# A change to a kernel

A Trainium2 kernel in Tile for eight cores. Each change is traced through the code before it is run; then its result is given, and at the end why.

## The inputs

From the reference program:

~~~python
kernel_name = 'mk_seq_postln_d1_jaxref_r4_5dc73c'
_drawn_inputs = setup_float32
def setup_float32(seed: int=0):
    np.random.seed(seed)
    _w = jnp.asarray
    def _L0_attn_setup():
        import jax, jax.numpy as jnp
        import numpy as np
        B, L, D = (8, 1024, 256)
        key = jax.random.key(0)
        k1, k2, k3, k4, k5 = jax.random.split(key, 5)
        s = 1.0 / np.sqrt(D)
        return {'x': jax.random.normal(k1, (B, L, D), dtype=jnp.float32), 'Wg': jax.random.uniform(k2, (1, D), dtype=jnp.float32, minval=-s, maxval=s), 'bg': jax.random.uniform(k3, (1,), dtype=jnp.float32, minval=-s, maxval=s), 'Wout': jax.random.uniform(k4, (D, D), dtype=jnp.float32, minval=-s, maxval=s), 'bout': jax.random.uniform(k5, (D,), dtype=jnp.float32, minval=-s, maxval=s)}
    _L0_attn_in = _L0_attn_setup()
    def _L0_ffn_setup():
        import jax, jax.numpy as jnp
        import numpy as np
        DIM = 256
        def _reference_tuple_inner(x, W_r, W_k, W_v, mu_r, mu_k):
            B, T, C = x.shape
            x_prev = jnp.concatenate([jnp.zeros((B, 1, C), x.dtype), x[:, :-1, :]], axis=1)
            xr = mu_r * x + (1.0 - mu_r) * x_prev
            xk = mu_k * x + (1.0 - mu_k) * x_prev
            r = jax.nn.sigmoid(jnp.einsum('btc,dc->btd', xr, W_r))
            k = jnp.einsum('btc,dc->btd', xk, W_k)
            k_act = jnp.square(jax.nn.relu(k))
            out = r * jnp.einsum('btc,dc->btd', k_act, W_v)
            new_state = x[:, -1, :]
            return (out, new_state)
        key = jax.random.key(0)
        ks = jax.random.split(key, 6)
        B, T, C = (8, 512, DIM)
        x = jax.random.normal(ks[0], (B, T, C), dtype=jnp.float32)
        s = 1.0 / np.sqrt(C)
        W_r = jax.random.uniform(ks[1], (C, C), jnp.float32, -s, s)
        W_k = jax.random.uniform(ks[2], (C, C), jnp.float32, -s, s)
        W_v = jax.random.uniform(ks[3], (C, C), jnp.float32, -s, s)
        mu_r = jax.random.uniform(ks[4], (C,), jnp.float32)
        mu_k = jax.random.uniform(ks[5], (C,), jnp.float32)
        return {'x': x, 'W_r': W_r, 'W_k': W_k, 'W_v': W_v, 'mu_r': mu_r, 'mu_k': mu_k}
    _L0_ffn_in = _L0_ffn_setup()
    _d = {'L0_attn_x': _L0_attn_in['x'], 'L0_attn_Wg': _L0_attn_in['Wg'], 'L0_attn_bg': _L0_attn_in['bg'], 'L0_attn_Wout': _L0_attn_in['Wout'], 'L0_attn_bout': _L0_attn_in['bout'], 'L0_ffn_W_r': _L0_ffn_in['W_r'], 'L0_ffn_W_k': _L0_ffn_in['W_k'], 'L0_ffn_W_v': _L0_ffn_in['W_v'], 'L0_ffn_mu_r': _L0_ffn_in['mu_r'], 'L0_ffn_mu_k': _L0_ffn_in['mu_k']}
    _x0 = _d['L0_attn_x']
    _d['L0_attn_x'] = jax.random.normal(jax.random.fold_in(jax.random.key(0), 1), (2, 2048, 256), dtype=_x0.dtype)
    del _x0
    return _d
def setup_float32(seed=0):
    import zlib
    import numpy as np
    out = dict(_drawn_inputs(seed))
    spreads = {}
    factors = {'L0_ffn_W_r': 3.084, 'L0_ffn_mu_r': 6.452}
    for name, (base, spread) in spreads.items():
        noise = np.random.default_rng([zlib.crc32(name.encode()), seed]).standard_normal(out[name].shape)
        drawn = base * np.exp(spread * noise) if base else spread * noise
        out[name] = jnp.asarray(drawn.astype(out[name].dtype))
    for name, factor in factors.items():
        out[name] = (out[name] * factor).astype(out[name].dtype)
    return out
def setup_inputs():
    return {k: jnp.asarray(v).astype(jnp.bfloat16) for k, v in setup_float32(0).items()}
~~~

## The kernel

This version passes the check below.

~~~python
from contextlib import ExitStack
from concourse import bass, mybir
from concourse.libnrt import (
    PhysicalAddress,
    get_dma_mask_from_physical,
    logical_to_physical_core_id,
)
from concourse.masks import make_identity
BF = mybir.dt.bfloat16
F32 = mybir.dt.float32
ACT = mybir.ActivationFunctionType
OP = mybir.AluOpType
POOL = mybir.EngineType.Pool
SP = mybir.EngineType.SP
NODE = 128
P = 128
T = 512
C = 256
NT = 4
EPS = 1e-5
N_WARM = 4
def input_shard_spec():
    return {"L0_attn_x": ("core_a", ("core_b", "hbm"), None)}
def _phys(node_id_4):
    return [logical_to_physical_core_id(lg, node_id_4, trn_type="TRN2") for lg in range(NODE)]
def _mask(src, dst, taken, n):
    free = get_dma_mask_from_physical(src, dst) & ~taken
    es = [e for e in range(16) if free >> e & 1][:n]
    assert len(es) == n
    return sum(1 << e for e in es)
def kernel(tc, ins, outs):
    nc = tc.nc
    x = ins["L0_attn_x"]
    out = outs[0]
    n_arms = NODE if _phys(0) == _phys(1) else 4 * NODE
    H = T // 2
    with ExitStack() as es:
        cst = es.enter_context(tc.sbuf_pool(name="cst", bufs=1))
        sb = es.enter_context(tc.sbuf_pool(name="sb", bufs=1))
        wk = es.enter_context(tc.sbuf_pool(name="wk", bufs=8))
        psy = es.enter_context(tc.psum_pool(name="psy", bufs=1))
        ps = es.enter_context(tc.psum_pool(name="ps", bufs=3))
        es.enter_context(
            tc.manual_schedule(
                engines={
                    mybir.EngineType.PE,
                    mybir.EngineType.Activation,
                    mybir.EngineType.DVE,
                    mybir.EngineType.Pool,
                }
            )
        )
        def bank(shape, dt, name, at="r"):
            if at == "r":
                return ps.tile(shape, dt, name=name, tag="r")
            return psy.tile(shape, dt, name=name, tag=at)
        rcvE = sb.tile([3, C], BF, name="rcvE")
        rcvP = sb.tile([3, 2], F32, name="rcvP")
        rcvX = sb.tile([1, C], BF, name="rcvX")
        dumE = sb.tile([1, 3, C], BF, name="dumE")
        dumP = sb.tile([3, 2], F32, name="dumP")
        dumX = sb.tile([1, C], BF, name="dumX")
        gat = [sb.tile([P, 8, C], BF, name=f"gat{j}") for j in range(NT)]
        o = [sb.tile([P, C], BF, name=f"o{j}") for j in range(NT)]
        xn = sb.tile([P, NT, C], BF, name="xn")
        xv = x[0].rearrange("(j p) c -> p j c", p=P)
        for i in range(2):
            nc.sync.dma_start(out=xn[:, 2 * i : 2 * i + 2, :], in_=xv[:, 2 * i : 2 * i + 2, :])
        wg = cst.tile([P, 2], BF, name="wg")
        bg = cst.tile([P, 1], BF, name="bg")
        wnat = {}
        mus = {}
        def load_w(k):
            w = cst.tile([P, 2, C], BF, name="n_" + k)
            nc.sync.dma_start(out=w[:], in_=ins[k].rearrange("(h p) c -> p h c", p=P))
            wnat[k] = w
        def load_mu(k):
            m = cst.tile([P, 2], BF, name="b_" + k)
            nc.sync.dma_start(out=m[:], in_=ins[k].rearrange("(h p) -> p h", p=P))
            mus[k] = m
        load_w("L0_attn_Wout")
        load_w("L0_ffn_W_k")
        bout = cst.tile([1, C], BF, name="bout")
        nc.sync.dma_start(out=bout[:], in_=ins["L0_attn_bout"][None, :])
        load_mu("L0_ffn_mu_k")
        load_mu("L0_ffn_mu_r")
        load_w("L0_ffn_W_r")
        load_w("L0_ffn_W_v")
        warm = cst.tile([P, T], BF, name="warm")
        nc.vector.memset(warm[:], 0.0)
        scr = cst.tile([P, 1], F32, name="scr")
        nc.scalar.activation(scr[:], warm[:, 0:1], ACT.Sigmoid)
        nc.gpsimd.dma_start(out=wg[:], in_=ins["L0_attn_Wg"][0].rearrange("(h p) -> p h", p=P))
        nc.gpsimd.dma_start(out=bg[:], in_=ins["L0_attn_bg"][None, :].broadcast_to([P, 1]))
        imp = cst.tile([P, H], BF, name="imp")
        nc.vector.memset(imp[:, P:H], 0.0)
        make_identity(nc, imp[:, 0:P])
        ident = imp[:, 0:P]
        nc.vector.memset(rcvE[:], 0.0)
        nc.vector.memset(rcvP[:], 1.0)
        nc.vector.memset(rcvX[:], 0.0)
        ones = cst.tile([1, P], BF, name="ones")
        nc.vector.memset(ones[:], 1.0)
        mhalf = cst.tile([P, 2], F32, name="mhalf")
        nc.vector.memset(mhalf[:], -0.5)
        wps = bank([P, T], F32, "wps", "w")
        def warm_pe(t, n, w=T):
            for _ in range(n):
                nc.tensor.matmul(t[:, 0:w], warm[:, 0:P], warm[:, 0:w], start=True, stop=True)
        warm_pe(wps, N_WARM)
        with tc.collective(
            replica_groups=[list(range(8))],
            shared_outs=[t[:] for t in (rcvE, rcvP, rcvX, dumE, dumP, dumX, *gat)],
            sems=3 + NT,
        ) as cc:
            semE, semP, semX = cc.sems[0:3]
            semG = cc.sems[3:]
            def arms(engines):
                for arm in tc.SwitchCoreId(engines, n=n_arms):
                    phys = _phys(arm.node_id_4 & 1)
                    r = arm.logical % 8
                    yield phys, arm.logical - r, r
            def send(phys, src, dst, out_ap, in_ap, sem, mask):
                pa = PhysicalAddress.from_phys(phys[dst])
                cc.remote_dma(out_ap, in_ap, remote_sem=sem, pid=pa.pnc, routing_id=pa.rid, dma_engine_mask=mask)
            xT = sb.tile([P, 2, T], BF, name="xT")
            wgb = cst.tile([P, 2, P], BF, name="wgb")
            fbg = cst.tile([P, 2], F32, name="fbg")
            for h in range(2):
                nc.gpsimd.tensor_copy(wgb[:, h, :], wg[:, h : h + 1].broadcast_to([P, P]))
            nc.gpsimd.tensor_scalar(fbg[:, 1:2], bg[:], -1.0, None, OP.mult)
            nc.gpsimd.tensor_copy(fbg[:, 0:1], bg[:])
            for t in range(2):
                for h in range(2):
                    pt = bank([P, H], BF, f"pt{t}{h}", f"y{2 * t + h}")
                    for i in range(2):
                        nc.tensor.transpose(pt[:, i * P : (i + 1) * P], xn[:, 2 * t + i, h * P : (h + 1) * P], ident)
                    cp = nc.scalar.copy if h == 0 else nc.vector.tensor_copy
                    cp(xT[:, h, t * H : (t + 1) * H], pt[:])
            def w_transpose(k, at="r"):
                pt = bank([P, 2, C], BF, "wpt" + k, at)
                for i in range(2):
                    for q in range(2):
                        nc.tensor.transpose(pt[:, i, q * P : (q + 1) * P], wnat[k][:, q, i * P : (i + 1) * P], ident)
                return pt
            wop = w_transpose("L0_attn_Wout")
            woT = cst.tile([P, 2, C], BF, name="woT")
            nc.vector.tensor_copy(woT[:], wop[:])
            a = sb.tile([P, T], F32, name="a")
            g = sb.tile([P, NT], F32, name="g")
            def gate(t):
                z = bank([P, H], F32, f"z{t}")
                for h in range(2):
                    nc.tensor.matmul(z[:], wgb[:, h, :], xT[:, h, t * H : (t + 1) * H], start=h == 0, stop=h == 1)
                nc.scalar.activation(a[:, t * H : (t + 1) * H], z[:], ACT.Sigmoid, bias=fbg[:, 1:2], scale=-1.0)
            gate(0)
            zc = bank([P, NT], F32, "zc", "w")
            for j in range(NT):
                for h in range(2):
                    nc.tensor.matmul(
                        zc[:, j : j + 1], xT[:, h, j * P : (j + 1) * P], wg[:, h : h + 1], start=h == 0, stop=h == 1
                    )
            nc.scalar.activation(g[:], zc[:], ACT.Sigmoid, bias=fbg[:, 0:1])
            gate(1)
            A = [sb.tile([P, H if j % 2 == 0 else P], BF, name=f"A{j}") for j in range(NT)]
            for j in range(NT):
                lo = j * P
                n = A[j].shape[1]
                nc.vector.tensor_tensor_scan(A[j][:], a[:, lo : lo + n], imp[:, 0:n], 0.0, OP.mult, OP.add)
            xw = sb.tile([P, NT, C], BF, name="xw")
            for j in range(NT):
                xp = bank([P, C], F32, f"xp{j}", "r" if j < 3 else "w")
                for h in range(2):
                    nc.tensor.matmul(xp[:], xT[:, h, j * P : (j + 1) * P], woT[:, h, :], start=h == 0, stop=h == 1)
                nc.scalar.mul(xw[:, j, :], xp[:], g[:, j : j + 1])
            y = [bank([P, C], F32, f"y{j}", f"y{j}") for j in range(NT)]
            def acc(j, lhsT, rhs, start=False):
                nc.tensor.matmul(y[j][:], lhsT, rhs, start=start, stop=True, skip_group_check=True)
            def dec(i, j):
                off = (j - i) * P
                return A[i][:, off : off + P]
            sc = sb.tile([1, 2, 3], BF, name="sc")
            nc.gpsimd.tensor_copy(sc[:, 0, :], a[0:1, 0:1].broadcast_to([1, 3]))
            pa = sb.tile([1, 1], F32, name="pa")
            nc.gpsimd.tensor_tensor(pa[:], a[0:1, 0:1], a[0:1, H : H + 1], OP.mult)
            nc.gpsimd.tensor_tensor(
                sc[:, 1, :], pa[:].broadcast_to([1, 3]), A[0][0:1, H - 1 : H].broadcast_to([1, 3]), OP.mult
            )
            m12 = {}
            for mk in ("L0_ffn_mu_k", "L0_ffn_mu_r"):
                mc = cst.tile([P, 2], F32, name="mc_" + mk)
                md = cst.tile([P, 2], F32, name="md_" + mk)
                nc.gpsimd.tensor_copy(mc[:], mus[mk][:])
                nc.gpsimd.tensor_scalar(md[:], mc[:], -1.0, 1.0, OP.mult, OP.add)
                m12[mk] = (mc, md)
            def resid(j):
                acc(j, ident, xn[:, j, :], start=True)
            ewA = bank([1, C], F32, "ewA")
            nc.tensor.matmul(ewA[:], A[0][:, H - 1 : H], xw[:, 0, :], start=True, stop=False)
            resid(0)
            resid(1)
            nc.tensor.matmul(ewA[:], A[1][:, P - 1 : P], xw[:, 1, :], start=False, stop=True)
            payA = sb.tile([1, C], BF, name="payA")
            nc.vector.tensor_scalar(payA[:], ewA[:], a[0:1, H : H + 1], None, OP.mult)
            bc = bank([3, T], F32, "bc")
            nc.tensor.matmul(bc[:, 0:H], sc[:, 0, :], A[0][0:1, :], start=True, stop=True)
            nc.tensor.matmul(bc[:, H:T], sc[:, 1, :], A[2][0:1, :], start=True, stop=True)
            pp = sb.tile([3, 1], F32, name="pp")
            nc.vector.tensor_copy(pp[:], bc[:, T - 1 : T])
            ew = bank([1, C], F32, "ew")
            nc.tensor.matmul(ew[:], A[2][:, H - 1 : H], xw[:, 2, :], start=True, stop=False)
            nc.tensor.matmul(ew[:], A[3][:, P - 1 : P], xw[:, 3, :], start=False, stop=False)
            wkp = w_transpose("L0_ffn_W_k", "w")
            nc.tensor.matmul(ew[:], A[2][0:1, H - 1 : H], payA[:], start=False, stop=True)
            payE = sb.tile([1, C], BF, name="payE")
            nc.scalar.copy(payE[:], ew[:])
            wrp = w_transpose("L0_ffn_W_r")
            resid(2)
            resid(3)
            for j in (0, 1):
                for i in range(0, j + 1):
                    acc(j, dec(i, j), xw[:, i, :])
            for phys, base, r in arms([POOL]):
                s, me = r % 4, base + r
                b4 = base + r - s
                taken = 0
                for d in (1, 2):
                    dst = b4 + (s + d) % 4
                    m = _mask(phys[me], phys[dst], taken, 1)
                    taken |= m
                    tgt = rcvP if s + d < 4 else dumP
                    if d == 1:
                        send(phys, me, dst, tgt[1:3, 0:1], pp[0:2, :], semP, m)
                    else:
                        send(phys, me, dst, tgt[2:3, 1:2], pp[0:1, :], semP, m)
                for d in (1, 2, 3):
                    dst = b4 + (s + d) % 4
                    m = _mask(phys[me], phys[dst], taken, 1)
                    taken |= m
                    tgt = rcvE[d - 1 : d, :] if s + d < 4 else dumE[0:1, d - 1, :]
                    send(phys, me, dst, tgt, payE[:], semE, m)
            for j in (2, 3):
                for i in range(2, j + 1):
                    acc(j, dec(i, j), xw[:, i, :])
            for j in (2, 3):
                acc(j, A[2][0:1, (j - 2) * P : (j - 1) * P], payA[:])
            for j in range(NT):
                acc(j, ones[:], bout[:])
            wk1 = cst.tile([P, 2, C], BF, name="wk1")
            wk2 = cst.tile([P, 2, C], BF, name="wk2")
            wr1 = cst.tile([P, 2, C], BF, name="wr1")
            wr2 = cst.tile([P, 2, C], BF, name="wr2")
            wvT = cst.tile([P, 2, C], BF, name="wvT")
            for m, w in enumerate((wk1, wk2)):
                for i in range(2):
                    nc.vector.tensor_scalar(w[:, i, :], wkp[:, i, :], m12["L0_ffn_mu_k"][m][:, i : i + 1], None, OP.mult)
            for m, w in enumerate((wr1, wr2)):
                for i in range(2):
                    nc.scalar.mul(w[:, i, :], wrp[:, i, :], m12["L0_ffn_mu_r"][m][:, i : i + 1])
            wvp = w_transpose("L0_ffn_W_v", "w")
            nc.scalar.copy(wvT[:], wvp[:])
            cc.wait_inc(semP, 2, acquire=[rcvP[:], dumP[:]])
            cAc = sb.tile([3, T], BF, name="cAc")
            nc.vector.tensor_scalar(cAc[:], bc[:], rcvP[:, 0:1], rcvP[:, 1:2], OP.mult, OP.mult)
            cc.wait_inc(semE, 3, acquire=[rcvE[:], dumE[:]])
            L = (0, 1, 3, 2)
            for j in L:
                acc(j, cAc[:, j * P : (j + 1) * P], rcvE[:])
            wps2 = bank([P, T], F32, "wps2")
            warm_pe(wps2, 9)
            x1 = sb.tile([P, NT, C], BF, name="x1")
            x1T = sb.tile([P, 2, T + 2], BF, name="x1T")
            st1 = {}
            def stats1(j0, j1):
                mv = wk.tile([P, 2, 2], F32, name="mv1")
                sts = []
                for j in (j0, j1):
                    st = wk.tile([P, 6], F32, name="st")
                    nc.vector.bn_stats(st[:], y[j][:])
                    sts.append(st)
                for n, st in enumerate(sts):
                    nc.vector.bn_aggr(mv[:, n, :], st[:])
                ve = wk.tile([P, 2], F32, name="ve1")
                nc.vector.tensor_scalar(ve[:], mv[:, :, 1], EPS, None, OP.add)
                rs = wk.tile([P, 2], F32, name="rs1")
                nc.gpsimd.tensor_tensor(rs[:], ve[:], mhalf[:], OP.pow)
                mn = wk.tile([P, 1], F32, name="mn1")
                nc.vector.tensor_scalar(mn[:], mv[:, 1, 0:1], -1.0, None, OP.mult)
                nm = wk.tile([P, 1], F32, name="nm1")
                nc.gpsimd.tensor_tensor(nm[:], mn[:], rs[:, 1:2], OP.mult)
                for n, j in enumerate((j0, j1)):
                    st1[j] = (mv[:, n, 0:1], rs[:, n : n + 1], nm[:])
            def norm1(j, act=False):
                m, rs, nm = st1[j]
                if act:
                    nc.scalar.activation(x1[:, j, :], y[j][:], ACT.Identity, bias=nm, scale=rs)
                else:
                    nc.vector.tensor_scalar(x1[:, j, :], y[j][:], m, rs, OP.subtract, OP.mult)
            def tr1(j, cp):
                pt = bank([P, 2, P], BF, "x1pt")
                for h in range(2):
                    nc.tensor.transpose(pt[:, h, :], x1[:, j, h * P : (h + 1) * P], ident)
                cp(x1T[:, :, 2 + j * P : 2 + (j + 1) * P], pt[:])
            def send_x():
                for phys, base, r in arms([POOL]):
                    s, me = r % 4, base + r
                    dst = base + r - s + (s + 1) % 4
                    tgt = rcvX if s < 3 else dumX
                    send(phys, me, dst, tgt[:], x1[P - 1 : P, 3, :], semX, _mask(phys[me], phys[dst], 0, 1))
            def halo():
                cc.wait_inc(semX, 1, acquire=[rcvX[:], dumX[:]])
                hp = bank([P, 2], F32, "hp")
                for h in range(2):
                    nc.tensor.matmul(hp[:, h : h + 1], rcvX[:, h * P : (h + 1) * P], ones[:, 0:1], start=True, stop=True)
                nc.scalar.copy(x1T[:, :, 1:2], hp[:])
            kps, rps, kas, rgs, vps, st2, y2s = {}, {}, {}, {}, {}, {}, {}
            where = {0: ("y0", "y1"), 1: ("y3", "y2"), 2: ("r", "r"), 3: ("y3", "y2")}
            def mm_k(j, parts=(0, 1), kr=(0, 1)):
                srcs = [[x1T[:, h, 2 - p + j * P : 2 - p + (j + 1) * P] for h in range(2)] for p in range(2)]
                if 0 in parts and 0 in kr:
                    kps[j] = bank([P, 2, P], F32, "kp", where[j][0])
                    rps[j] = bank([P, C], F32, "rp", where[j][1])
                def mm(out_, lhsT, rhs, first):
                    nc.tensor.matmul(out_, lhsT, rhs, start=first, stop=True, skip_group_check=True)
                for p in parts if 0 in kr else ():
                    for q in range(2):
                        for h in range(2):
                            w = (wk1, wk2)[p]
                            mm(kps[j][:, q, :], w[:, h, q * P : (q + 1) * P], srcs[p][h], p == 0 and q == 0 and h == 0)
                for p in parts if 1 in kr else ():
                    for h in range(2):
                        mm(rps[j][:], srcs[p][h], (wr1, wr2)[p][:, h, :], p == 0 and h == 0)
            def act_k(j):
                kr = wk.tile([P, 2, P], BF, name="kr")
                ka = wk.tile([P, 2, P], BF, name="ka")
                nc.scalar.activation(kr[:], kps[j][:], ACT.Relu)
                nc.scalar.activation(ka[:], kr[:], ACT.Square)
                kas[j] = ka
            def act_r(j):
                rg = wk.tile([P, C], F32, name="rg")
                nc.scalar.activation(rg[:], rps[j][:], ACT.Sigmoid)
                rgs[j] = rg
            def mm_v(j):
                vp = bank([P, C], F32, "vp", "w" if j in (1, 3) else "r")
                for q in range(2):
                    nc.tensor.matmul(vp[:], kas[j][:, q, :], wvT[:, q, :], start=q == 0, stop=q == 1)
                vps[j] = vp
            def dve_y(j, last=False):
                rv = wk.tile([P, C], BF, name="rv")
                nc.vector.tensor_tensor(rv[:], vps[j][:], rgs[j][:], OP.mult)
                y2 = wk.tile([P, C], BF, name="y2")
                nc.vector.tensor_tensor(y2[:], rv[:], x1[:, j, :], OP.add)
                y2s[j] = y2
                st = wk.tile([P, 6], F32, name="st")
                mv = wk.tile([P, 2], F32, name="mv")
                ve = wk.tile([P, 1], F32, name="ve")
                rs = wk.tile([P, 1], F32, name="rs")
                nc.vector.bn_stats(st[:], y2[:])
                nc.vector.bn_aggr(mv[:], st[:])
                (nc.vector if last else nc.gpsimd).tensor_scalar(ve[:], mv[:, 1:2], EPS, None, OP.add)
                nc.gpsimd.tensor_tensor(rs[:], ve[:], mhalf[:, 0:1], OP.pow)
                nm = None
                if not last:
                    nm = wk.tile([P, 1], F32, name="nm")
                    nc.gpsimd.tensor_tensor(ve[:], mv[:, 0:1], rs[:], OP.mult)
                    nc.gpsimd.tensor_scalar(nm[:], ve[:], -1.0, None, OP.mult)
                st2[j] = (mv, rs, nm)
            def norm2(j):
                mv, rs, nm = st2[j]
                if nm is None:
                    nc.vector.tensor_scalar(o[j][:], y2s[j][:], mv[:, 0:1], rs[:], OP.subtract, OP.mult)
                else:
                    nc.scalar.activation(o[j][:], y2s[j][:], ACT.Identity, bias=nm[:], scale=rs[:])
            incs = {}
            def send_o(j):
                incs[j] = cc.remote_dma_broadcast_einops(
                    gat[j][:], o[j][:], remote_sem=semG[j], repeat="R p f -> S p R f"
                )
            ca, cv = nc.scalar.copy, nc.vector.tensor_copy
            stats1(0, 1)
            stats1(3, 2)
            norm1(0)
            norm1(1, True)
            tr1(0, ca)
            warm_pe(wps2, 2)
            tr1(1, ca)
            norm1(3)
            send_x()
            mm_k(0, (0,))
            norm1(2, True)
            tr1(3, cv)
            mm_k(1, kr=(0,))
            tr1(2, cv)
            mm_k(1, kr=(1,))
            act_k(1)
            act_r(1)
            mm_k(2)
            mm_v(1)
            act_k(2)
            act_r(2)
            dve_y(1)
            mm_k(3)
            mm_v(2)
            halo()
            act_k(3)
            act_r(3)
            dve_y(2)
            mm_k(0, (1,))
            mm_v(3)
            norm2(1)
            send_o(1)
            act_k(0)
            act_r(0)
            dve_y(3)
            mm_v(0)
            norm2(2)
            send_o(2)
            dve_y(0, True)
            norm2(3)
            send_o(3)
            norm2(0)
            send_o(0)
            outv = out.rearrange("b (s j p) c -> j p (b s) c", s=4, j=NT, p=P)
            for j in (1, 2, 3, 0):
                cc.wait_inc(semG[j], incs[j], acquire=[gat[j][:]])
            for phys, base, r in arms([SP]):
                if r == 0:
                    for j in (1, 2, 3, 0):
                        nc.sync.dma_start(out=outv[j], in_=gat[j][:])
~~~

## The check

Each version is built for the chip and then run in the instruction-level simulator with its race detector on. The run must end, and the outputs must be finite and agree with the reference within bounds. A version can fail by a data race, a semaphore race, a deadlock, NaN or inf, wrong values, a read of memory that it has not written, or a refusal by the build. The simulator fills memory that was never written with NaN and refuses most reads of bytes that still belong to an earlier tile. Tile gives a tile its slot at its first write; tiles of one tag take their slots in the order in which the code first writes them, while other ready work may be reordered; a deadlock over slots is found when the kernel is built. The race detector takes semaphore waits and drains, with what follows from them, as order. Queue order serves between TensorE's matmuls and transposes, except in the row-tile case below; on another engine it does not order a compute instruction's write after an earlier compute instruction's read, whatever the distance. It also counts as data races, when nothing orders them, two engines on one PSUM bank and 32-partition quadrant, reads included; two matmuls from different row tiles of one tiling mode into one bank and quadrant; and two Pool instructions in which different Q7 cores both read or both write the same 16 partitions, the cores being counted from each operand's start partition. A wait on an engine's compute instruction covers its earlier compute instructions. Most reads of SBUF or PSUM bytes last written under another tensor's name are refused, padding included.

## Change 1, to the kernel above

~~~diff
--- before.py
+++ after.py
@@ -54,7 +54,7 @@
             if at == "r":
                 return ps.tile(shape, dt, name=name, tag="r")
             return psy.tile(shape, dt, name=name, tag=at)
-        rcvE = sb.tile([3, C], BF, name="rcvE")
+        rcvE = sb.tile([4, C], BF, name="rcvE")
         rcvP = sb.tile([3, 2], F32, name="rcvP")
         rcvX = sb.tile([1, C], BF, name="rcvX")
         dumE = sb.tile([1, 3, C], BF, name="dumE")
@@ -80,8 +80,6 @@
             mus[k] = m
         load_w("L0_attn_Wout")
         load_w("L0_ffn_W_k")
-        bout = cst.tile([1, C], BF, name="bout")
-        nc.sync.dma_start(out=bout[:], in_=ins["L0_attn_bout"][None, :])
         load_mu("L0_ffn_mu_k")
         load_mu("L0_ffn_mu_r")
         load_w("L0_ffn_W_r")
@@ -101,6 +99,8 @@
         nc.vector.memset(rcvX[:], 0.0)
         ones = cst.tile([1, P], BF, name="ones")
         nc.vector.memset(ones[:], 1.0)
+        cAc = sb.tile([4, T], BF, name="cAc")
+        nc.vector.memset(cAc[:], 1.0)
         mhalf = cst.tile([P, 2], F32, name="mhalf")
         nc.vector.memset(mhalf[:], -0.5)
         wps = bank([P, T], F32, "wps", "w")
@@ -111,7 +111,7 @@
         with tc.collective(
             replica_groups=[list(range(8))],
             shared_outs=[t[:] for t in (rcvE, rcvP, rcvX, dumE, dumP, dumX, *gat)],
-            sems=3 + NT,
+            sems=4 + NT,
         ) as cc:
             semE, semP, semX = cc.sems[0:3]
             semG = cc.sems[3:]
@@ -123,6 +123,7 @@
             def send(phys, src, dst, out_ap, in_ap, sem, mask):
                 pa = PhysicalAddress.from_phys(phys[dst])
                 cc.remote_dma(out_ap, in_ap, remote_sem=sem, pid=pa.pnc, routing_id=pa.rid, dma_engine_mask=mask)
+            nc.sync.dma_start(out=rcvE[3:4, :], in_=ins["L0_attn_bout"][None, :])
             xT = sb.tile([P, 2, T], BF, name="xT")
             wgb = cst.tile([P, 2, P], BF, name="wgb")
             fbg = cst.tile([P, 2], F32, name="fbg")
@@ -195,10 +196,12 @@
                 m12[mk] = (mc, md)
             def resid(j):
                 acc(j, ident, xn[:, j, :], start=True)
+            resid(0)
+            resid(1)
             ewA = bank([1, C], F32, "ewA")
             nc.tensor.matmul(ewA[:], A[0][:, H - 1 : H], xw[:, 0, :], start=True, stop=False)
-            resid(0)
-            resid(1)
+            acc(0, dec(0, 0), xw[:, 0, :])
+            acc(1, dec(0, 1), xw[:, 0, :])
             nc.tensor.matmul(ewA[:], A[1][:, P - 1 : P], xw[:, 1, :], start=False, stop=True)
             payA = sb.tile([1, C], BF, name="payA")
             nc.vector.tensor_scalar(payA[:], ewA[:], a[0:1, H : H + 1], None, OP.mult)
@@ -211,15 +214,13 @@
             nc.tensor.matmul(ew[:], A[2][:, H - 1 : H], xw[:, 2, :], start=True, stop=False)
             nc.tensor.matmul(ew[:], A[3][:, P - 1 : P], xw[:, 3, :], start=False, stop=False)
             wkp = w_transpose("L0_ffn_W_k", "w")
+            acc(1, dec(1, 1), xw[:, 1, :])
             nc.tensor.matmul(ew[:], A[2][0:1, H - 1 : H], payA[:], start=False, stop=True)
             payE = sb.tile([1, C], BF, name="payE")
             nc.scalar.copy(payE[:], ew[:])
             wrp = w_transpose("L0_ffn_W_r")
             resid(2)
             resid(3)
-            for j in (0, 1):
-                for i in range(0, j + 1):
-                    acc(j, dec(i, j), xw[:, i, :])
             for phys, base, r in arms([POOL]):
                 s, me = r % 4, base + r
                 b4 = base + r - s
@@ -244,52 +245,45 @@
                     acc(j, dec(i, j), xw[:, i, :])
             for j in (2, 3):
                 acc(j, A[2][0:1, (j - 2) * P : (j - 1) * P], payA[:])
-            for j in range(NT):
-                acc(j, ones[:], bout[:])
             wk1 = cst.tile([P, 2, C], BF, name="wk1")
             wk2 = cst.tile([P, 2, C], BF, name="wk2")
             wr1 = cst.tile([P, 2, C], BF, name="wr1")
             wr2 = cst.tile([P, 2, C], BF, name="wr2")
             wvT = cst.tile([P, 2, C], BF, name="wvT")
-            for m, w in enumerate((wk1, wk2)):
-                for i in range(2):
-                    nc.vector.tensor_scalar(w[:, i, :], wkp[:, i, :], m12["L0_ffn_mu_k"][m][:, i : i + 1], None, OP.mult)
+            for i in range(2):
+                nc.vector.tensor_scalar(wk1[:, i, :], wkp[:, i, :], m12["L0_ffn_mu_k"][0][:, i : i + 1], None, OP.mult)
+            for i in range(2):
+                nc.scalar.mul(wk2[:, i, :], wkp[:, i, :], m12["L0_ffn_mu_k"][1][:, i : i + 1])
             for m, w in enumerate((wr1, wr2)):
                 for i in range(2):
                     nc.scalar.mul(w[:, i, :], wrp[:, i, :], m12["L0_ffn_mu_r"][m][:, i : i + 1])
+            cc.wait_inc(semP, 2, acquire=[rcvP[:], dumP[:]])
+            nc.vector.tensor_scalar(cAc[0:3, :], bc[:], rcvP[:, 0:1], rcvP[:, 1:2], OP.mult, OP.mult)
+            cc.wait_inc(semE, 3, acquire=[rcvE[:], dumE[:]])
+            for j in (0, 1, 3, 2):
+                acc(j, cAc[:, j * P : (j + 1) * P], rcvE[:])
             wvp = w_transpose("L0_ffn_W_v", "w")
             nc.scalar.copy(wvT[:], wvp[:])
-            cc.wait_inc(semP, 2, acquire=[rcvP[:], dumP[:]])
-            cAc = sb.tile([3, T], BF, name="cAc")
-            nc.vector.tensor_scalar(cAc[:], bc[:], rcvP[:, 0:1], rcvP[:, 1:2], OP.mult, OP.mult)
-            cc.wait_inc(semE, 3, acquire=[rcvE[:], dumE[:]])
-            L = (0, 1, 3, 2)
-            for j in L:
-                acc(j, cAc[:, j * P : (j + 1) * P], rcvE[:])
             wps2 = bank([P, T], F32, "wps2")
-            warm_pe(wps2, 9)
+            warm_pe(wps2, 7)
             x1 = sb.tile([P, NT, C], BF, name="x1")
             x1T = sb.tile([P, 2, T + 2], BF, name="x1T")
             st1 = {}
-            def stats1(j0, j1):
-                mv = wk.tile([P, 2, 2], F32, name="mv1")
-                sts = []
-                for j in (j0, j1):
-                    st = wk.tile([P, 6], F32, name="st")
-                    nc.vector.bn_stats(st[:], y[j][:])
-                    sts.append(st)
-                for n, st in enumerate(sts):
-                    nc.vector.bn_aggr(mv[:, n, :], st[:])
-                ve = wk.tile([P, 2], F32, name="ve1")
-                nc.vector.tensor_scalar(ve[:], mv[:, :, 1], EPS, None, OP.add)
-                rs = wk.tile([P, 2], F32, name="rs1")
-                nc.gpsimd.tensor_tensor(rs[:], ve[:], mhalf[:], OP.pow)
-                mn = wk.tile([P, 1], F32, name="mn1")
-                nc.vector.tensor_scalar(mn[:], mv[:, 1, 0:1], -1.0, None, OP.mult)
-                nm = wk.tile([P, 1], F32, name="nm1")
-                nc.gpsimd.tensor_tensor(nm[:], mn[:], rs[:, 1:2], OP.mult)
-                for n, j in enumerate((j0, j1)):
-                    st1[j] = (mv[:, n, 0:1], rs[:, n : n + 1], nm[:])
+            def stats1(j, act=False):
+                st = wk.tile([P, 6], F32, name="st")
+                mv = wk.tile([P, 2], F32, name="mv")
+                ve = wk.tile([P, 1], F32, name="ve")
+                rs = wk.tile([P, 1], F32, name="rs")
+                nm = wk.tile([P, 1], F32, name="nm")
+                nc.vector.bn_stats(st[:], y[j][:])
+                nc.vector.bn_aggr(mv[:], st[:])
+                nc.vector.tensor_scalar(ve[:], mv[:, 1:2], EPS, None, OP.add)
+                nc.gpsimd.tensor_tensor(rs[:], ve[:], mhalf[:, 0:1], OP.pow)
+                if act:
+                    mn = wk.tile([P, 1], F32, name="mn")
+                    nc.vector.tensor_scalar(mn[:], mv[:, 0:1], -1.0, None, OP.mult)
+                    nc.gpsimd.tensor_tensor(nm[:], mn[:], rs[:], OP.mult)
+                st1[j] = (mv[:, 0:1], rs[:], nm[:])
             def norm1(j, act=False):
                 m, rs, nm = st1[j]
                 if act:
@@ -312,7 +306,7 @@
                 hp = bank([P, 2], F32, "hp")
                 for h in range(2):
                     nc.tensor.matmul(hp[:, h : h + 1], rcvX[:, h * P : (h + 1) * P], ones[:, 0:1], start=True, stop=True)
-                nc.scalar.copy(x1T[:, :, 1:2], hp[:])
+                nc.vector.tensor_copy(x1T[:, :, 1:2], hp[:])
             kps, rps, kas, rgs, vps, st2, y2s = {}, {}, {}, {}, {}, {}, {}
             where = {0: ("y0", "y1"), 1: ("y3", "y2"), 2: ("r", "r"), 3: ("y3", "y2")}
             def mm_k(j, parts=(0, 1), kr=(0, 1)):
@@ -330,6 +324,12 @@
                 for p in parts if 1 in kr else ():
                     for h in range(2):
                         mm(rps[j][:], srcs[p][h], (wr1, wr2)[p][:, h, :], p == 0 and h == 0)
+            def dve_k(j):
+                ka = wk.tile([P, 2, P], BF, name="ka")
+                nc.vector.scalar_tensor_tensor(
+                    out=ka[:], in0=kps[j][:], scalar=0.0, in1=kps[j][:], op0=OP.max, op1=OP.mult
+                )
+                kas[j] = ka
             def act_k(j):
                 kr = wk.tile([P, 2, P], BF, name="kr")
                 ka = wk.tile([P, 2, P], BF, name="ka")
@@ -345,85 +345,93 @@
                 for q in range(2):
                     nc.tensor.matmul(vp[:], kas[j][:, q, :], wvT[:, q, :], start=q == 0, stop=q == 1)
                 vps[j] = vp
-            def dve_y(j, last=False):
+            def dve_y1(j):
                 rv = wk.tile([P, C], BF, name="rv")
                 nc.vector.tensor_tensor(rv[:], vps[j][:], rgs[j][:], OP.mult)
+                y2s[j] = rv
+            def dve_y2(j):
                 y2 = wk.tile([P, C], BF, name="y2")
-                nc.vector.tensor_tensor(y2[:], rv[:], x1[:, j, :], OP.add)
+                nc.vector.tensor_tensor(y2[:], y2s[j][:], x1[:, j, :], OP.add)
                 y2s[j] = y2
                 st = wk.tile([P, 6], F32, name="st")
+                nc.vector.bn_stats(st[:], y2[:])
+                st2[j] = st
+            def dve_y3(j, eng, last=False):
                 mv = wk.tile([P, 2], F32, name="mv")
                 ve = wk.tile([P, 1], F32, name="ve")
                 rs = wk.tile([P, 1], F32, name="rs")
-                nc.vector.bn_stats(st[:], y2[:])
-                nc.vector.bn_aggr(mv[:], st[:])
+                nc.vector.bn_aggr(mv[:], st2[j][:])
                 (nc.vector if last else nc.gpsimd).tensor_scalar(ve[:], mv[:, 1:2], EPS, None, OP.add)
                 nc.gpsimd.tensor_tensor(rs[:], ve[:], mhalf[:, 0:1], OP.pow)
-                nm = None
-                if not last:
-                    nm = wk.tile([P, 1], F32, name="nm")
-                    nc.gpsimd.tensor_tensor(ve[:], mv[:, 0:1], rs[:], OP.mult)
-                    nc.gpsimd.tensor_scalar(nm[:], ve[:], -1.0, None, OP.mult)
-                st2[j] = (mv, rs, nm)
-            def norm2(j):
-                mv, rs, nm = st2[j]
-                if nm is None:
-                    nc.vector.tensor_scalar(o[j][:], y2s[j][:], mv[:, 0:1], rs[:], OP.subtract, OP.mult)
-                else:
-                    nc.scalar.activation(o[j][:], y2s[j][:], ACT.Identity, bias=nm[:], scale=rs[:])
-            incs = {}
-            def send_o(j):
-                incs[j] = cc.remote_dma_broadcast_einops(
-                    gat[j][:], o[j][:], remote_sem=semG[j], repeat="R p f -> S p R f"
-                )
+                eng.tensor_scalar(o[j][:], y2s[j][:], mv[:, 0:1], rs[:], OP.subtract, OP.mult)
+            PIECES = {1: (semG[1], 0, P), 2: (semG[2], 0, P), 3: (semG[3], 0, P)}
+            TAIL = ((semG[0], 0, P // 2), (semG[4], P // 2, P))
+            def send_o(*pieces):
+                for phys, base, r in arms([POOL]):
+                    me = base + r
+                    if r:
+                        for j, (sem, lo, hi) in pieces:
+                            send(
+                                phys, me, base, gat[j][lo:hi, r, :], o[j][lo:hi, :], sem,
+                                get_dma_mask_from_physical(phys[me], phys[base]),
+                            )
             ca, cv = nc.scalar.copy, nc.vector.tensor_copy
-            stats1(0, 1)
-            stats1(3, 2)
+            stats1(0)
+            stats1(1, True)
             norm1(0)
+            tr1(0, ca)
             norm1(1, True)
-            tr1(0, ca)
-            warm_pe(wps2, 2)
+            stats1(3)
             tr1(1, ca)
+            stats1(2, True)
             norm1(3)
-            send_x()
             mm_k(0, (0,))
             norm1(2, True)
             tr1(3, cv)
+            send_x()
             mm_k(1, kr=(0,))
-            tr1(2, cv)
+            tr1(2, ca)
+            dve_k(1)
             mm_k(1, kr=(1,))
-            act_k(1)
             act_r(1)
-            mm_k(2)
+            mm_k(2, kr=(0,))
+            act_k(2)
             mm_v(1)
-            act_k(2)
+            mm_k(2, kr=(1,))
+            dve_y1(1)
             act_r(2)
-            dve_y(1)
-            mm_k(3)
+            dve_y2(1)
+            halo()
+            mm_k(3, kr=(0,))
+            act_k(3)
             mm_v(2)
-            halo()
-            act_k(3)
+            mm_k(3, kr=(1,))
+            dve_y1(2)
             act_r(3)
-            dve_y(2)
-            mm_k(0, (1,))
+            dve_y3(1, nc.gpsimd)
+            send_o((1, PIECES[1]))
+            dve_y2(2)
+            mm_k(0, (1,), kr=(0,))
+            act_k(0)
             mm_v(3)
-            norm2(1)
-            send_o(1)
-            act_k(0)
+            mm_k(0, (1,), kr=(1,))
+            dve_y1(3)
             act_r(0)
-            dve_y(3)
+            dve_y3(2, nc.gpsimd)
+            send_o((2, PIECES[2]))
+            dve_y2(3)
             mm_v(0)
-            norm2(2)
-            send_o(2)
-            dve_y(0, True)
-            norm2(3)
-            send_o(3)
-            norm2(0)
-            send_o(0)
+            dve_y1(0)
+            dve_y3(3, nc.gpsimd)
+            dve_y2(0)
+            dve_y3(0, nc.vector, True)
+            send_o((3, PIECES[3]), (0, TAIL[0]), (0, TAIL[1]))
             outv = out.rearrange("b (s j p) c -> j p (b s) c", s=4, j=NT, p=P)
-            for j in (1, 2, 3, 0):
-                cc.wait_inc(semG[j], incs[j], acquire=[gat[j][:]])
-            for phys, base, r in arms([SP]):
+            for phys, base, r in arms([POOL, SP]):
                 if r == 0:
+                    total = sum(get_dma_mask_from_physical(phys[base + q], phys[base]).bit_count() for q in range(1, 8))
                     for j in (1, 2, 3, 0):
-                        nc.sync.dma_start(out=outv[j], in_=gat[j][:])
+                        nc.sync.dma_start(out=outv[j, :, 0, :], in_=o[j][:])
+                        for sem, lo, hi in (PIECES[j],) if j else TAIL:
+                            cc.wait_inc(sem, total, acquire=[gat[j][lo:hi]])
+                            nc.sync.dma_start(out=outv[j, lo:hi, 1:8, :], in_=gat[j][lo:hi, 1:8, :])
~~~

### Trace

1. Hunks in order:
- `rcvE` grows to `[4, C]`. The `bout` tile and its load go.
- `cAc` moves up as `[4, T]`, memset to 1.0. `sems` becomes `4 + NT`.
- A sync DMA writes bout to `rcvE[3:4, :]` inside the collective.
- `resid(0)` and `resid(1)` move before `ewA`. The local `acc` calls for tiles 0 and 1 are interleaved.
- The `ones`×`bout` accumulations go. `wk2` is scaled on ScalarE.
- The `semP` and `semE` waits now precede `wvp` (tag `w`). Warm-up count is 7.
- `stats1` is per tile. The halo copy moves to VectorE.
- `dve_k` is new. `dve_y` splits in three and the output norm moves to Pool or VectorE.
- The broadcast becomes sends to rank 0 on semG[0..4], with waits inside an SP/POOL arm. The schedule is reordered.

2. Bias row: does row 3 have an owner before it is read? `nc.vector.memset(rcvE[:], 0.0)` writes all four rows, then the sync DMA writes row 3 under the same name. Peers write `rcvE[d - 1 : d, :]` with d=1..3, so rows 0, 1 and 2 only. Row 3 is disjoint from them, and Tile orders the local DMA before the matmul that reads `rcvE[:]`. The memset comes before the collective opens.

3. `cAc`: the memset writes rows 0..3. Then `cAc[0:3, :]` receives bc times the two scalars, and both instructions start at partition 0. Row 3 stays 1.0, so each K=4 matmul adds 1.0·bout once per token. That replaces the removed `acc(j, ones[:], bout[:])`. For s=0 the remote rows are zero by memset and `rcvP` is 1.0, so the values are finite.

4. Accumulation into y0..y3: `resid(0)` has `start=True` and precedes `acc(0, dec(0, 0), ...)`. Tile 1 gets resid, dec(0,1), dec(1,1). Tiles 2 and 3 keep their lines. Every term of the old loops appears once. The open `ewA` group lies in another bank, so no start flag clears its bits.

5. `wkp` is now read by VectorE (`wk1`) and ScalarE (`wk2`). Is that a bank conflict? The two reads share bank and quadrants. Tile serializes a same-bank pair of two engines within a tensor, so a dependency separates them. `wvp` takes tag `w` after both reads, and neither read depends on `wvp`.

6. Slots on `r` (three): bc, ew and wrp are released by the cAc write, the payE copy and the wr muls, all ahead of their successors. Then come wps2, four x1pt, kp2, rp2, hp, vp2 and vp0. PE order in the tail is kp2, vp1, rp2, hp, kp3, vp2, rp3. When vp2 wants a slot, kp2 is freed by `act_k(2)`, which waits on nothing later on PE. kp3 on y3 needs `dve_k(1)`, and rp3 on y2 needs `act_r(1)`; both are earlier on their engines. rp1 on y2 is first written after `norm1(2, True)`. No cycle appears.

7. `wk` has 8 buffers. `st`, `mv`, `ve` and `rs` each have 4+4=8 tiles, so none is reused. `nm` in `stats1(j)` without act is never written, and `norm1` without act never reads it.

8. `dve_k(1)`: `nc.vector.scalar_tensor_tensor(out=ka[:], in0=kps[j][:], scalar=0.0, in1=kps[j][:], op0=OP.max, op1=OP.mult)`. Where do the two tensor inputs lie? `kps[1] = bank([P, 2, P], F32, "kp", "y3")` comes from `psy`, a PSUM pool. Both `in0` and `in1` are therefore PSUM tensors. Is that legal for VectorE? The Trainium skill's PSUM page allows a VectorE instruction at most one tensor input from PSUM, and says a second one is read as zeros with no error on the chip. The exceptions are pointer scalars and the match pairs; `in1` is neither. Followed through, max(k,0)·0 gives ka = 0 for tile 1, vp1 = 0, and y2 collapses to x1 for 128 of each core's 512 rows. The operand breaks a hardware rule on every schedule. Either the builder refuses it or, if the rule is modelled only in execution, a quarter of the rows is wrong.

9. The other VectorE instructions: `dve_y1` reads one PSUM tensor (vps) and one SBUF tensor (rgs). `bn_stats` reads one PSUM tensor. The halo copy has one PSUM source. Pool's `eng.tensor_scalar` reads y2, mv and rs, all SBUF, at partition 0 with full width, so each Q7 core stays on its own partitions.

10. Halo: `send_x` follows `norm1(3)`, and its source row is `x1[P-1:P, 3, :]`. `halo()` precedes `mm_k(0, (1,), ...)`, which reads column 1. Ring progress needs only norm1(3) on the peer, which does not depend on its halo, so the wait is met.

11. Final gather: semG has 8−3=5 entries, and `semG[4]` is the last. Ranks 1..7 send `o[j][lo:hi]` into `gat[j][lo:hi, r, :]` on rank 0. The earlier waits (2 for two one-engine sends, 3 for three) fit one increment per engine in the mask, and `total` sums the mask bits for q=1..7. Each piece has its own semaphore, tail halves included, so one piece cannot satisfy another's wait. Rank 0 reads slots 1:8, all received, and writes its own rows from `o[j]`. The merged (b s) step works because 4·512 = 2048.

12. Weighing: values, slots, semaphores and the gather close. The remaining fault is the pair of PSUM operands in `dve_k(1)`, certain on every schedule. If the operand rule is checked, a build refusal comes first; wrong values come second. The printed lines do not show whether the builder enforces the rule, so a pass stays possible.

Verdict before the run: the build refuses it (chance of passing: 42 in 100).

### Result

The version was refused by the build.

~~~text
AssertionError: scalar_tensor_tensor: in0 and in1 cannot both be in PSUM; an instruction reads at most one non-scalar input from PSUM (copy one to SBUF first)
~~~

## Trying a fix

Step 8 found this fault: the message's `in0` and `in1` are both `kps[1]`, bank `y3`, in `dve_k`, the change's new helper. One read must come from SBUF. Clipping into SBUF first and squaring there keeps this work on VectorE; no other printed instruction pairs PSUM inputs.

~~~diff
--- before.py
+++ after.py
@@ -326,8 +326,8 @@
                         mm(rps[j][:], srcs[p][h], (wr1, wr2)[p][:, h, :], p == 0 and h == 0)
             def dve_k(j):
+                kr = wk.tile([P, 2, P], BF, name="kr")
                 ka = wk.tile([P, 2, P], BF, name="ka")
-                nc.vector.scalar_tensor_tensor(
-                    out=ka[:], in0=kps[j][:], scalar=0.0, in1=kps[j][:], op0=OP.max, op1=OP.mult
-                )
+                nc.vector.tensor_scalar(kr[:], kps[j][:], 0.0, None, OP.max)
+                nc.vector.tensor_tensor(ka[:], kr[:], kr[:], OP.mult)
                 kas[j] = ka
             def act_k(j):
~~~

The first instruction reads one PSUM tensor and the second reads only SBUF, so the refusal has no ground left. The bf16 rounding matches `act_k`. Tags `kr` and `ka` reach four tiles each against 8 buffers, and `kps[1]` is released by an earlier VectorE read, so no slot cycle arises. What remains is whatever the refusal hid: the unwritten `nm` tiles, the halo copy's shapes, the bias row in a shared tile, or the counts of the gather. Chance of passing: 72 in 100.

The patched version passed the check.

The run confirms that the refusal is gone and that nothing it hid fails the check; the patched version was not run on a chip. The patch cures the fault: `kps[j]` is read from PSUM once, and the squaring reads SBUF only. It gives up the single fused instruction and rounds the clipped value to bf16 before squaring. The second instruction could also have multiplied `kr` by `kps[j]`, with one PSUM input.

## Why change 1 failed

The deciding rule is in the message and also on the Trainium skill's PSUM page: a VectorE instruction may take at most one tensor input from PSUM, and naming the same tile twice still makes two inputs. Before the change `act_k` did this work for every tile: its `ACT.Relu` read the matmul result once, on ScalarE, and its `ACT.Square` read only the SBUF tile `kr`.

The trace in hindsight. The trace's verdict was right, and for the right cause. Step 8 decided it: it traced the operand to its pool, counted the tensor inputs and applied the one-input rule.

Step 12 left open whether the builder enforces the rule; the message settles that it does. The patched version, which differs from the failing one only inside `dve_k`, passed, so the rest of the change breaks nothing in the check.

To carry over. When a VectorE instruction has two tensor inputs, as when elementwise work on a matmul result is fused into one instruction, trace each back to its pool: at most one may be in PSUM, even when both are the same tile. Pointer scalars do not count.
